# A change to a kernel

A Trainium2 kernel in raw Bass. Each change is traced through the code before it is run; then its result is given, and at the end why.

## The inputs

The reference program's inputs, by name, type and shape:

~~~text
x: float32 [4, 256, 256]
ctx_1024: float32 [4, 256, 128]
pos_1xS: int32 [1, 256]
mask_BxS_ik0: int32 [4, 256]
mask_BxS2_bk0: bool [4, 256]
L0_xattn_W_mem: float32 [256, 128]
L0_xattn_W_gate: float32 [256, 512]
L0_xattn_b_gate: float32 [256]
L0_xattn_norm_w: float32 [256]
L1_xattn_ln_in_w: float32 [256]
L1_xattn_ln_post_attn_w: float32 [256]
L1_xattn_ln_post_cross_w: float32 [256]
L1_xattn_v_qkv: float32 [256, 768]
L1_xattn_l_qkv: float32 [256, 768]
L1_xattn_v_dense: float32 [256, 256]
L1_xattn_l_dense: float32 [256, 256]
L1_xattn_cq_w: float32 [256, 128]
L1_xattn_ckv_w: float32 [128, 256]
L1_xattn_cdense_w: float32 [128, 256]
L1_xattn_v_gate: float32 [256, 688]
L1_xattn_v_up: float32 [256, 688]
L1_xattn_v_down: float32 [688, 256]
L1_xattn_l_gate: float32 [256, 688]
L1_xattn_l_up: float32 [256, 688]
L1_xattn_l_down: float32 [688, 256]
L2_xattn_ln_q_g: float32 [256]
L2_xattn_ln_q_b: float32 [256]
L2_xattn_Wq: float32 [256, 1024]
L2_xattn_Wkv: float32 [128, 2048]
L2_xattn_Wo: float32 [1024, 256]
L2_xattn_attn_gate: float32 [1]
L2_xattn_ln_ff_g: float32 [256]
L2_xattn_ln_ff_b: float32 [256]
L2_xattn_W1: float32 [256, 1024]
L2_xattn_W2: float32 [1024, 256]
L2_xattn_ff_gate: float32 [1]
L3_xattn_W_mem: float32 [256, 128]
L3_xattn_W_gate: float32 [256, 512]
L3_xattn_b_gate: float32 [256]
L3_xattn_norm_w: float32 [256]
~~~

## The kernel

This version passes the check below. Parts that the changes do not touch are left out, as marked.

~~~python
from contextlib import ExitStack
import numpy as np
import concourse.bass as bass
from concourse import mybir
F32 = mybir.dt.float32
F32R = mybir.dt.float32r
BF16 = mybir.dt.bfloat16
I32 = mybir.dt.int32
U8 = mybir.dt.uint8
ALU = mybir.AluOpType
# ... lines 11 to 20 stand in the diff
I_PAD = 768
IC = I_PAD // P
INNER = 1024
NC2 = INNER // P
BIG = 2.0 ** 100
SELF, CROSS, LATENT = range(3)
BLOCKS = [(SELF, 0, 16), (CROSS, 0, 16), (LATENT, 0, 8), (LATENT, 8, 8)]
HEAD_DIM = [16, 8, 64]
SCALE = [16 ** -0.5, 8 ** -0.5, 64 ** -0.5]
GROUP = [4, 8, 1]
# ... lines 31 to 34 left out
    at = [0]
# ... lines 36 to 60 left out
        self.sem, self.per_pass = sem, per_pass
    def at(self, it, k):
        return self.sem, it * self.per_pass + k
class Steps:
    def __init__(self, engine, raised, it):
        self.engine, self.raised, self.it, self.n = engine, raised, it, 0
    def done(self, instruction):
# ... lines 68 to 73 stand in the diff
        def sb(name, cols, dt=F32):
            return stack.enter_context(nc.sbuf_tensor(name, [P, cols], dt))
# ... lines 76 to 96 left out
        class Lane:
            def __init__(self, t):
# ... lines 99 to 103 left out
                self.ps = stack.enter_context(nc.psum_tensor(f"ps_{'AB'[t]}", [P, 4, 512], F32))
# ... lines 105 to 192 left out
            def values(self, a, h, kt):
                at = kt * VROW + V_PAD + h * P - HEAD_DIM[a] * (h % GROUP[a])
                return self.v[:, at:at + P]
# ... lines 196 to 204 stand in the diff
            at = j * PLACE_COLS + 32 * start
# ... lines 206 to 213 left out
        GROUP_BASE = [0, 4, 6]
        block = stack.enter_context(nc.Block())
        @block.sync
        def _(sp):
            for L in lanes:
                sp.sem_inc(L.out_in_dram.sem, 16)
            sp.dma_start(const[:], const_d).then_inc(const_in.sem, 16)
            sp.dma_start(constb[:], constb_d.bitcast(BF16)).then_inc(const_in.sem, 16)
            sp.dma_start(lanes[1].big[:, 0:T_END], trig_d).then_inc(const_in.sem, 16)
            sp.dma_start(vec[:], vec_d).then_inc(const_in.sem, 16)
            sp.dma_start(pos_i[:], pos_d.rearrange("a s -> (a s)").partition_broadcast(P))\
                .then_inc(const_in.sem, 16)
# ... lines 226 to 233 stand in the diff
                    sp.dma_start(L.xin[:], x_d[bass.ds(n, 1)].rearrange("a p n -> (a p) n"))\
                        .then_inc(L.inputs_in.sem, 16)
                    sp.dma_start(L.expert_i[:],
# ... lines 237 to 240 left out
                    sp.dma_start(L.keep_row[0:1, :], keep_row_d[bass.ds(n, 1)].bitcast(U8)).then_inc(L.inputs_in.sem, 16)
                sp.dma_start(attn_w[:], l1a_d).then_inc(weights_in["l1a"].sem, 16)
                sp.dma_start(ffn_w[:], l1m_d).then_inc(weights_in["l1m"].sem, 16)
# ... lines 244 to 265 stand in the diff
        @block.gpsimd
        def _(pool):
            def wait(sem, value):
                pool.wait_ge(sem, value)
                pool.sem_inc(pool_waits.sem, 1)
            with pool.Fori(0, PAIRS) as it:
                for L in lanes:
                    wait(L.out_in_dram.sem, it * 16 + 16)
                    nc.gpsimd.memset(L.max_rows[:], 0.0)
                    nc.gpsimd.memset(L.mask_row[:], 0.0).then_inc(L.rows_cleared.sem, 1)
                for L in lanes:
                    wait(*L.sq_ready.at(it, 1))
                    nc.gpsimd.memset(L.v[:], 0.0).then_inc(L.v_cleared.sem, 1)
                    wait(*L.v_cleared.at(it, 1))
# ... lines 280 to 282 left out
                for L in lanes:
                    wait(*L.pv_done.at(it, HEADS))
                    for kt in range(ST):
                        nc.gpsimd.memset(L.slots(kt, 8, 8), 0.0)
# ... lines 287 to 294 stand in the diff
        @block.tensor
        def _(pe):
# ... lines 297 to 299 left out
            for half, table in enumerate((T_COS, T_SIN)):
                for c in range(ST):
                    last = mm(lanes[0].half(0, half), lanes[1].big[:, table + c * P:table + (c + 1) * P],
# ... lines 303 to 310 stand in the diff
                        pe.wait_ge(weights_in["gm"].sem, it * 32 + 16 * (g + 1))
# ... lines 312 to 355 left out
                def sum_squares(L, n):
                    pe.wait_ge(*L.sq_ready.at(it, n + 1))
                    for c in range(DC):
                        last = mm(L.half(2, 0), ones, L.chunk(L.sq, c), start=(c == 0), stop=(c == DC - 1))
                    last.then_inc(L.sumsq_done.sem, 1)
                def layer_norm_sum(L, n):
                    pe.wait_ge(*L.added.at(it, 3 + n))
                    pe.wait_ge(*L.v_saved.at(it, 6))
                    for c in range(DC):
                        last = mm(L.half(3, 0), ones, L.chunk(L.x, c), start=(c == 0), stop=(c == DC - 1))
                    last.then_inc(L.sum_done.sem, 1)
                def self_qkv(L):
# ... lines 368 to 371 left out
                    for m in range(4):
                        for i, (at, src, c) in enumerate(parts):
                            last = mm(L.half(m // 2, m % 2), w(attn_w, at, c, m * P, (m + 1) * P, 3 * D),
# ... lines 375 to 385 stand in the diff
                        last = mm(L.half(m // 2, m % 2), rot, L.chunk(L.big, m), start=True, stop=True)
                    last.then_inc(L.rot_done.sem, 1)
                def stack_queries_and_keys(L, a):
# ... lines 389 to 409 left out
                def query(L, a, h):
                    tile = h % 8 // 2 if a == LATENT else h // SHARE[a]
                    return lambda lo, hi, part=0: L.chunk(L.q, 4 * part + tile, lo, hi)
                def scores_for_max(L, block):
                    a, h0, heads = BLOCKS[block]
# ... lines 415 to 419 left out
                    else:
                        pe.wait_ge(*L.q_ready.at(it, 4 + 2 * (a == CROSS)))
                    for h in range(heads):
                        pe.wait_ge(*L.key_ready.at(it, n0 + min(heads, max(
# ... lines 424 to 427 left out
                        for qt in range(ST):
# ... lines 429 to 431 left out
                            if a == SELF:
                                last = mm(L.half(bank, qt, qt * P, (qt + 1) * P), identb,
                                          constb[:, KB_CAUSAL:KB_CAUSAL + P], start=False, stop=True)
# ... lines 435 to 440 stand in the diff
                    pe.wait_ge(*L.max_ready.at(it, a * HEADS + h0 + heads))
                    turned = L.ps[0:32, 3, 0:P].bitcast(BF16)
                    for qt in range(ST):
                        last = nc.tensor.transpose(turned[:, qt * P:(qt + 1) * P],
                                                   L.max_parts[:, qt * 32:(qt + 1) * 32], identb)
                    last.then_inc(L.max_turned.sem, 1)
                def attend(L, block):
                    a, h0, heads = BLOCKS[block]
# ... lines 449 to 469 left out
                    def weigh(h):
# ... lines 471 to 475 left out
                        if h == 0:
                            pe.wait_ge(*L.v_saved.at(it, [1, 2, 6][a]))
                            if a > SELF:
                                pe.wait_ge(*L.v_resized.at(it, a))
                        for kt in range(ST):
                            lo = kt * P if a == SELF else 0
# ... lines 482 to 486 left out
                        last.then_inc(L.pv_done.sem, 1)
                    for h in range(heads + 1):
                        if h < heads:
# ... lines 490 to 495 stand in the diff
                        i = 0
# ... lines 497 to 501 left out
                    last.then_inc(L.added_done.sem, 1)
                def cross_qkv(L):
                    pe.wait_ge(*L.normed.at(it, 3))
# ... lines 505 to 513 left out
                def cross_dense(L):
                    pe.wait_ge(*L.head_out.at(it, GROUP_BASE[CROSS] + 2))
                    for m in range(DC):
                        last = mm(L.half(0, m), attn_w[:, A_CDENSE + m * P:A_CDENSE + (m + 1) * P],
                                  L.chunk(L.big2, 0), start=True, stop=True)
                    last.then_inc(L.added_done.sem, 1)
                def experts_up(L):
# ... lines 521 to 523 left out
                    for m in range(IC):
                        if m >= 4:
                            pe.wait_ge(*L.hidden.at(it, m - 3))
                        for half, (wv, wl) in enumerate(((M_VGATE, M_LGATE), (M_VUP, M_LUP))):
                            i = 0
                            for at, src in ((wv, L.xv), (wl, L.xl)):
                                for c in range(DC):
# ... lines 531 to 537 stand in the diff
                    for m in range(DC):
                        i = 0
                        for k in range(IC):
                            if m == 0:
                                pe.wait_ge(*L.hidden.at(it, max(k + 1, 4)))
                            for at, src in ((M_VDOWN, L.big), (M_LDOWN, L.big2)):
# ... lines 544 to 550 stand in the diff
                    pe.wait_ge(*L.added.at(it, 3))
                    for j in range(4):
                        kt, n = j // 2, j % 2
                        mm(L.ps[:, j, :], L.ctx[:, kt * P:(kt + 1) * P],
                           attn_w[:, Q_WKV + INNER + n * 512:Q_WKV + INNER + (n + 1) * 512],
                           start=True, stop=True).then_inc(L.v_done.sem, 1)
                def latent_k(L, half):
                    if half == 0:
                        pe.wait_ge(*L.v_saved.at(it, 4))
                    for m in range(4):
                        last = mm(L.half(m // 2, m % 2),
                                  attn_w[:, Q_WKV + (4 * half + m) * P:Q_WKV + (4 * half + m + 1) * P],
                                  L.ctx[:], start=True, stop=True)
                        if m % 2:
                            last.then_inc(L.k_done.sem, 1)
                def latent_q(L, half):
# ... lines 567 to 577 left out
                def latent_dense(L):
                    if L.t == 0:
                        pe.wait_ge(weights_in["l2f"].sem, it * 16 + 16)
                    pe.wait_ge(*L.head_out.at(it, GROUP_BASE[LATENT] + HEADS))
                    for m in range(DC):
                        for k in range(NC2):
                            last = mm(L.half(0, m), w(ffn_w, F_WO, k, m * P, (m + 1) * P, D),
                                      L.chunk(L.big2, k), start=(k == 0), stop=(k == NC2 - 1))
                    last.then_inc(L.added_done.sem, 1)
                def ffn_up(L):
                    pe.wait_ge(*L.normed.at(it, 6))
                    for m in range(NC2):
                        for c in range(DC):
                            last = mm(L.half(m // 2, m % 2), w(ffn_w, F_W1, c, m * P, (m + 1) * P, INNER),
# ... lines 592 to 597 stand in the diff
                            if m == 0 and k % 2 == 0:
# ... lines 599 to 605 stand in the diff
                def gated_memory(g):
                    each(memory_projection, g)
                    each(gm_scores, g)
# ... lines 609 to 648 stand in the diff
        def _(act):
# ... lines 650 to 655 left out
            fn(sin[:], lanes[0].half(0, 1), ACT.Copy).then_inc(trig_ready.sem, 1)
# ... lines 657 to 664 stand in the diff
                        fn(L.big2[:, j * 512:(j + 1) * 512], L.ps[:, j, :], ACT.Copy)\
                            .then_inc(L.mem_saved.sem, 1)
                def gm_exp(L, g):
                    act.wait_ge(*L.gm_max.at(it, g + 1))
                    for qt in range(ST):
                        fn(L.chunk(L.big, qt), L.half(2, qt), ACT.Exp, bias=L.stat[:, 2 + qt:3 + qt],
                           scale=D ** -0.5, accum_out=L.stat[:, 4 + qt:5 + qt]).then_inc(L.gm_exp.sem, 1)
                def gm_context_save(L, g):
                    act.wait_ge(*L.gm_context.at(it, g + 1))
                    fn(L.xv[:], L.ps[:, 0, :], ACT.Copy).then_inc(L.gm_context_saved.sem, 1)
# ... lines 675 to 680 left out
                def rstd(L, n):
                    eps = const[:, K_EPS + (n in (4, 5)):K_EPS + (n in (4, 5)) + 1]
                    act.wait_ge(*L.sumsq_done.at(it, n + 1))
                    step.done(fn(L.rstd[:], L.half(2, 0), ACT.Ln, bias=eps, scale=1.0 / D))
# ... lines 685 to 693 stand in the diff
                def cross_hi(L):
                    act.wait_ge(*L.cross_done.at(it, 1))
                    act.wait_ge(*L.scores_t.at(it, HEADS))
                    fn(L.parts[:, 0:512], L.ps[:, 0, :], ACT.Copy).then_inc(L.hi_ready.sem, 1)
                def stacked_queries(L, a):
                    n = 0 if a == SELF else 4
                    if a == CROSS:
                        act.wait_ge(*L.scores_t.at(it, HEADS))
                    for j in range(HEADS // SHARE[a] // 2):
                        act.wait_ge(*L.q_stacked.at(it, n + j + 1))
                        fn(L.q[:, j * 512:(j + 1) * 512], L.ps[:, j + (2 if a == CROSS else 0), :], ACT.Copy)\
                            .then_inc(L.q_ready.sem, 1)
                def latent_v_save(L):
# ... lines 707 to 714 stand in the diff
                def latent_q_hi(L, half):
                    if half == 0:
                        act.wait_ge(*L.scores_t.at(it, 2 * HEADS))
                    for j in range(2):
                        act.wait_ge(*L.q2_done.at(it, 2 * half + j + 1))
                        fn(L.q[:, j * 512:(j + 1) * 512], L.ps[:, 2 + j, :], ACT.Copy)\
                            .then_inc(L.q2_saved.sem, 1)
                def max_save(L, block):
# ... lines 723 to 733 left out
                def probabilities(L, block):
                    a, h0, heads = BLOCKS[block]
                    def exps(h):
# ... lines 737 to 745 left out
                        else:
                            lo = P if a == SELF else 0
                            last = fn(dst[:, lo:512], L.ps[:, h % 2, lo:512], ACT.Exp, scale=SCALE[a])
                        last.then_inc(L.probs_ready.sem, 1)
                    def reciprocals(g):
                        r = L.recip[0:64, (g % 2) * S:(g % 2 + 1) * S]
                        act.wait_ge(*L.pv_done.at(it, a * HEADS + (g + 1) * GROUP[a]))
                        if g >= 2:
                            act.wait_ge(*L.head_out.at(it, GROUP_BASE[a] + g - 1))
                        step.done(fn(r, L.ps[64:P, 2 + g % 2, 0:S], ACT.Ln))
                        fn(r, r, ACT.Exp, scale=-1.0).then_inc(L.recip_ready.sem, 1)
                    for h in range(heads + 1):
                        if h < heads:
# ... lines 759 to 764 stand in the diff
                        if m >= 2:
# ... lines 766 to 776 stand in the diff
                def log_exp_table():
                    nc.scalar.preload_act_table_set("natural_log_exp_and_others")
                def gated_memory(g):
                    each(memory_save, g)
                    each(gm_exp, g)
# ... lines 782 to 814 stand in the diff
            tt = nc.vector.tensor_tensor
# ... lines 816 to 824 left out
            def spread(row, n):
# ... lines 826 to 833 stand in the diff
                    tt(L.is_v[:, 0:S - 1], L.sq[:, 0:S - 1], L.sq[:, 1:S], ALU.mult)
                    nc.vector.memset(L.is_v[:, S - 1:S], 0.0)
                    ts(L.key_bias[:], L.keep_col[:], 0.0, -BIG * SCALE[LATENT], ALU.is_equal, ALU.mult)
# ... lines 837 to 840 left out
                def gm_max(L, g):
# ... lines 842 to 844 left out
                    ts(L.stat[:, 2:4], L.stat[:, 0:2], -D ** -0.5, None, ALU.mult).then_inc(L.gm_max.sem, 1)
# ... lines 846 to 894 left out
                def self_lo(L):
                    dve.wait_ge(*L.hi_ready.at(it, 1))
                    tt(L.parts[:, 1024:2048], L.big[:, 1024:2048], L.parts[:, 0:1024].bitcast(F32),
                       ALU.subtract).then_inc(L.lo_ready.sem, 1)
# ... lines 899 to 902 left out
                def stacked_keys(L, a):
                    n = 0 if a == SELF else 4
                    own = K_OWN16 if a == SELF else K_OWN8
                    for h in range(HEADS):
# ... lines 907 to 909 left out
                        if h == 8 and a == SELF:
                            dve.wait_ge(*L.k_stacked.at(it, 4))
# ... lines 912 to 917 stand in the diff
                        if h % 4 == 0:
                            dve.wait_ge(*L.k_done.at(it, 2 * half + h // 4 + 1))
                        src, mask = L.half(h // 4, h // 2 % 2), const[:, K_HALF + h % 2:K_HALF + h % 2 + 1]
# ... lines 921 to 926 stand in the diff
                        tt(L.q[:, 1024 + j * 512:1024 + (j + 1) * 512], L.ps[:, 2 + j, :],
                           L.q[:, j * 512:(j + 1) * 512].bitcast(F32), ALU.subtract).then_inc(L.q2_lo.sem, 1)
                def cross_values(L):
                    dve.wait_ge(*L.v_done.at(it, 2))
                    dve.wait_ge(*L.pv_done.at(it, HEADS))
# ... lines 932 to 936 left out
                def maxima(L, block):
                    a, h0, heads = BLOCKS[block]
                    mx = L.max[:, 0:ST * heads].rearrange("p (q h) -> p q h", q=ST)
                    for h in range(heads):
                        dve.wait_ge(*L.scores.at(it, a * HEADS + h0 + h + 1))
                        if a == SELF:
                            nc.vector.tensor_reduce(mx[:, 0:1, h], L.ps[:, h % 4, 0:P], AX.X, ALU.max)
                            last = nc.vector.tensor_reduce(mx[:, 1:2, h], L.ps[:, h % 4, S:2 * S], AX.X, ALU.max)
                        else:
# ... lines 946 to 951 stand in the diff
                    step.done(nc.vector.tensor_copy(parts[:, :, 0, :], mx))
# ... lines 953 to 963 stand in the diff
                def add(L, n):
                    dve.wait_ge(*L.added_done.at(it, n + 1))
# ... lines 966 to 969 left out
                    else:
                        if n == 3:
                            dve.wait_ge(tanh_ready.sem, 1)
                        last = stt(out=x, in0=src, scalar=tanh_gates[:, n - 3:n - 2], in1=x,
                                   op0=ALU.mult, op1=ALU.add)
                    last.then_inc(L.added.sem, 1)
                    dve.wait_ge(*L.added.at(it, n + 1))
                def hidden(L):
                    for m in range(IC):
                        dve.wait_ge(*L.silu_ready.at(it, m + 1))
                        s = L.probs[:, (m % 2) * 512:(m % 2) * 512 + S]
                        h = L.probs[:, (m % 2) * 512 + S:(m % 2) * 512 + 2 * S]
# ... lines 982 to 987 stand in the diff
                        last = stt(out=L.chunk(L.xl, c), in0=L.half(3, 0), scalar=-1.0 / D, in1=L.chunk(L.x, c),
                                   op0=ALU.mult, op1=ALU.add)
                    step.done(last)
                    square(L, L.xl)
                def each(stage, *args):
                    for L in lanes:
                        stage(L, *args)
# ... lines 995 to 1003 left out
                for L in lanes:
                    if L.t == 0:
# ... lines 1006 to 1054 stand in the diff
                assert step.n == vec_step.per_pass, step.n
# ... lines 1056 to 1069 left out
    for at, table in ((T_COS, np.cos(emb)), (T_SIN, np.sin(emb))):
# ... lines 1071 to 1094 left out
def kernel(**inputs):
# ... lines 1096 to 1105 left out
    def pack(*parts):
        return np.ascontiguousarray(np.concatenate(parts, axis=1))
    one = "L1_xattn_"
# ... lines 1109 to 1122 stand in the diff
                    a[one + "cdense_w"]),
        "l1m": pack(*[chunks(padded(a[one + n], D, I_PAD)) for n in ("v_gate", "l_gate", "v_up", "l_up")]),
# ... lines 1125 to 1132 left out
    }
# ... lines 1134 to 1141 stand in the diff
~~~

## The check

Each version is built for the chip and then run in the instruction-level simulator with its race detector on. The run must end, and the outputs must be finite and agree with the reference within bounds. A version can fail by a data race, a semaphore race, a deadlock, NaN or inf, wrong values, a read of memory that it has not written, or a refusal by the build. The simulator fills memory that was never written with NaN and refuses most reads of bytes that still belong to an earlier tile.

## Change 1, to the kernel above

~~~diff
--- before.py
+++ after.py
@@ -11,10 +11,10 @@
 ACT = mybir.ActivationFunctionType
 AX = mybir.AxisListType
 P = 128
-B, S, D = 4, 256, 256
+BATCH, S, D = 4, 256, 256
 C = 128
 LANES = 2
-PAIRS = B // LANES
+PAIRS = BATCH // LANES
 DC = D // P
 ST = S // P
 HEADS = 16
@@ -68,6 +68,15 @@
         self.n += 1
         instruction.then_inc(self.raised.sem, 1)
         self.engine.wait_ge(*self.raised.at(self.it, self.n))
+def alternate(first, second, rate=1):
+    for _ in first:
+        for _ in range(rate):
+            next(second, None)
+    for _ in second:
+        pass
+def alone(stage):
+    for _ in stage:
+        pass
 def build(nc, x_d, ctx_d, pos_d, expert_d, keep_row_d, keep_col_d, gm_d, l1a_d, l1m_d, l1d_d, l2q_d, l2f_d,
           vec_d, const_d, constb_d, trig_d, out_d):
     with ExitStack() as stack:
@@ -196,9 +205,9 @@
             def slots(self, kt, lo, width):
                 at = kt * VROW + V_PAD
                 return self.v[:, at:at + HEADS * P].rearrange("p (h c) -> p h c", c=P)[:, :, lo:lo + width]
-        lanes = [Lane(t) for t in range(LANES)]
+        lanes = A, B = [Lane(t) for t in range(LANES)]
         pos_i = lanes[0].xv[:, 0:S].bitcast(I32)
-        down_w = lanes[0].v
+        down_w = lanes[1].v
         def w(tile, at, chunk, lo, hi, width):
             return tile[:, at + chunk * width + lo:at + chunk * width + hi]
         def stack_place(start, j):
@@ -226,8 +235,6 @@
             sp.dma_start(gm_w[:], gm_d[0]).then_inc(weights_in["gm"].sem, 16)
             with sp.Fori(0, PAIRS) as it:
                 for L in lanes:
-                    for M in lanes:
-                        sp.wait_ge(M.out_in_dram.sem, it * 16 + 16)
                     n = it * LANES + L.t
                     sp.dma_start(L.ctx[:], ctx_d[bass.ds(n, 1)].rearrange("a p n -> (a p) n"))\
                         .then_inc(L.inputs_in.sem, 16)
@@ -244,22 +251,17 @@
                 for L in lanes:
                     sp.wait_ge(*L.gate_done.at(it, 1))
                 sp.dma_start(gm_w[:], gm_d[1]).then_inc(weights_in["gm"].sem, 16)
-                sp.wait_ge(*lanes[0].pv_done.at(it, 2 * HEADS))
+                sp.wait_ge(*lanes[1].pv_done.at(it, 2 * HEADS))
                 sp.dma_start(down_w[:, 0:M_DOWN_END], l1d_d).then_inc(weights_in["l1d"].sem, 16)
                 for L in lanes:
                     sp.wait_ge(*L.added_done.at(it, 2))
                 sp.dma_start(attn_w[:, 0:Q_END], l2q_d).then_inc(weights_in["l2q"].sem, 16)
                 for L in lanes:
-                    sp.wait_ge(*L.added_done.at(it, 3))
+                    sp.wait_ge(*L.up_done.at(it, IC))
                 sp.dma_start(ffn_w[:, 0:F_END], l2f_d).then_inc(weights_in["l2f"].sem, 16)
                 for L in lanes:
                     sp.wait_ge(*L.gate_done.at(it, 2))
                 sp.dma_start(gm_w[:], gm_d[0]).then_inc(weights_in["gm"].sem, 16)
-                for L in lanes:
-                    sp.wait_ge(*L.normed.at(it, 7))
-                    n = it * LANES + L.t
-                    sp.dma_start(out_d[bass.ds(n, 1)].rearrange("a p n -> (a p) n"), L.xn[:])\
-                        .then_inc(L.out_in_dram.sem, 16)
             sp.wait_ge(weights_in["gm"].sem, 16 + PAIRS * 32)
             for L in lanes:
                 sp.wait_ge(L.out_in_dram.sem, 16 + PAIRS * 16)
@@ -287,8 +289,10 @@
                         last = nc.gpsimd.memset(L.slots(kt, 72, 8), 0.0)
                     last.then_inc(L.v_resized.sem, 1)
                 for L in lanes:
-                    for M in lanes:
-                        wait(*M.added_done.at(it, 3))
+                    wait(*L.pv_done.at(it, 2 * HEADS))
+                    if L.t == 1:
+                        for M in lanes:
+                            wait(*M.added_done.at(it, 3))
                     for kt in range(ST):
                         last = nc.gpsimd.memset(L.slots(kt, 64, HEAD_DIM[LATENT]), 1.0)
                     last.then_inc(L.v_resized.sem, 1)
@@ -303,8 +307,6 @@
                               lanes[0].chunk(lanes[0].big, c), start=(c == 0), stop=(c == ST - 1))
             last.then_inc(trig_done.sem, 1)
             with pe.Fori(0, PAIRS) as it:
-                for L in lanes:
-                    pe.wait_ge(L.out_in_dram.sem, it * 16 + 16)
                 pe.wait_ge(trig_ready.sem, 1)
                 def memory_projection(L, g):
                     if L.t == 0:
@@ -375,11 +377,14 @@
                                       L.chunk(src, c), start=(i == 0), stop=(i == 3))
                         if m % 2:
                             last.then_inc(L.qk_done.sem, 1)
+                        yield
                     for kt in range(ST):
                         for i, (at, src, c) in enumerate(parts):
                             last = mm(L.half(3, kt), L.chunk(src, c, kt * P, (kt + 1) * P),
                                       w(attn_w, at, c, 2 * D, 3 * D, 3 * D), start=(i == 0), stop=(i == 3))
-                    last.then_inc(L.v_done.sem, 1)
+                        if kt == ST - 1:
+                            last.then_inc(L.v_done.sem, 1)
+                        yield
                 def rotate_halves(L):
                     pe.wait_ge(*L.qk_saved.at(it, 2))
                     for m in range(4):
@@ -435,6 +440,7 @@
                             elif a == LATENT:
                                 last = mm(L.half(bank, qt), onerow, L.mask_row[:], start=False, stop=True)
                         last.then_inc(L.scores.sem, 1)
+                        yield
                 def turn_max(L, block):
                     a, h0, heads = BLOCKS[block]
                     pe.wait_ge(*L.max_split.at(it, block + 1))
@@ -490,6 +496,7 @@
                             scores(h)
                         if h >= 1:
                             weigh(h - 1)
+                        yield
                 def self_dense(L):
                     pe.wait_ge(*L.split.at(it, 2))
                     for m in range(DC):
@@ -531,7 +538,9 @@
                                     last = mm(L.half(m % 4, half), w(ffn_w, at, c, m * P, (m + 1) * P, I_PAD),
                                               L.chunk(src, c), start=(i == 0), stop=(i == 3))
                                     i += 1
-                        last.then_inc(L.up_done.sem, 1)
+                            if half:
+                                last.then_inc(L.up_done.sem, 1)
+                            yield
                 def experts_down(L):
                     if L.t == 0:
                         pe.wait_ge(weights_in["l1d"].sem, it * 16 + 16)
@@ -544,7 +553,9 @@
                                 last = mm(L.half(2 + m, 0), w(down_w, at, k, m * P, (m + 1) * P, D),
                                           L.chunk(src, k), start=(i == 0), stop=(i == 2 * IC - 1))
                                 i += 1
-                    last.then_inc(L.added_done.sem, 1)
+                            if m == DC - 1 and k == IC - 1:
+                                last.then_inc(L.added_done.sem, 1)
+                            yield
                 def latent_v(L):
                     if L.t == 0:
                         pe.wait_ge(weights_in["l2q"].sem, it * 16 + 16)
@@ -592,6 +603,7 @@
                                       L.chunk(L.xn, c), start=(c == 0), stop=(c == DC - 1))
                         if m % 2:
                             last.then_inc(L.w1_done.sem, 1)
+                            yield
                 def ffn_down(L):
                     for m in range(DC):
                         for k in range(NC2):
@@ -599,7 +611,10 @@
                                 pe.wait_ge(*L.gelu_ready.at(it, k // 2 + 1))
                             last = mm(L.half(0, m), w(ffn_w, F_W2, k, m * P, (m + 1) * P, D),
                                       L.chunk(L.big, k), start=(k == 0), stop=(k == NC2 - 1))
-                    last.then_inc(L.added_done.sem, 1)
+                            if m == DC - 1 and k == NC2 - 1:
+                                last.then_inc(L.added_done.sem, 1)
+                            if k % 4 == 3:
+                                yield
                 def each(stage, *args):
                     for L in lanes:
                         stage(L, *args)
@@ -609,40 +624,83 @@
                     each(gm_turn, g)
                     each(gm_context, g)
                     each(gm_gate, g)
+                def to_self(L):
+                    rotate_halves(L)
+                    yield
+                    yield
+                    stack_queries_and_keys(L, SELF)
+                    for _ in range(1 + HEADS):
+                        yield
+                    yield from scores_for_max(L, 0)
+                    turn_max(L, 0)
+                def to_cross(L):
+                    self_dense(L)
+                    yield
+                    sum_squares(L, 2)
+                    yield
+                    yield
+                    cross_qkv(L)
+                    yield
+                    stack_queries_and_keys(L, CROSS)
+                    for _ in range(1 + HEADS):
+                        yield
+                    yield from scores_for_max(L, 1)
+                    turn_max(L, 1)
+                def to_experts(L):
+                    cross_dense(L)
+                    yield
+                    sum_squares(L, 3)
+                    yield
+                def to_latent(L):
+                    latent_v(L)
+                    yield
+                    layer_norm_sum(L, 0)
+                    yield
+                    sum_squares(L, 4)
+                    yield
+                    yield from to_latent_half(L, 0)
+                def to_latent_half(L, half):
+                    latent_k(L, half)
+                    yield
+                    latent_q(L, half)
+                    yield
+                    for _ in range(8):
+                        yield
+                    yield from scores_for_max(L, 2 + half)
+                    turn_max(L, 2 + half)
+                def to_ffn(L):
+                    latent_dense(L)
+                    yield
+                    layer_norm_sum(L, 1)
+                    yield
+                    sum_squares(L, 5)
+                    yield
+                def experts(L):
+                    yield from experts_up(L)
+                    yield from experts_down(L)
+                def feed_forward(L):
+                    yield from ffn_up(L)
+                    yield from ffn_down(L)
+                def first_norm(L):
+                    sum_squares(L, 1)
+                    yield
                 gated_memory(0)
                 each(sum_squares, 0)
-                each(sum_squares, 1)
-                each(self_qkv)
-                each(rotate_halves)
-                each(stack_queries_and_keys, SELF)
-                each(scores_for_max, 0)
-                each(turn_max, 0)
-                each(attend, 0)
-                each(self_dense)
-                each(sum_squares, 2)
-                each(cross_qkv)
-                each(stack_queries_and_keys, CROSS)
-                each(scores_for_max, 1)
-                each(turn_max, 1)
-                each(attend, 1)
-                each(cross_dense)
-                each(sum_squares, 3)
-                each(experts_up)
-                each(experts_down)
-                each(latent_v)
-                each(layer_norm_sum, 0)
-                each(sum_squares, 4)
-                for half in range(2):
-                    each(latent_k, half)
-                    each(latent_q, half)
-                    each(scores_for_max, 2 + half)
-                    each(turn_max, 2 + half)
-                    each(attend, 2 + half)
-                each(latent_dense)
-                each(layer_norm_sum, 1)
-                each(sum_squares, 5)
-                each(ffn_up)
-                each(ffn_down)
+                sum_squares(A, 1)
+                alternate(self_qkv(A), first_norm(B))
+                alternate(self_qkv(B), to_self(A))
+                alternate(attend(A, 0), to_self(B), 2)
+                alternate(attend(B, 0), to_cross(A), 2)
+                alternate(attend(A, 1), to_cross(B), 2)
+                alternate(attend(B, 1), to_experts(A))
+                alternate(experts(A), to_experts(B))
+                alternate(experts(B), to_latent(A), 2)
+                alternate(attend(A, 2), to_latent(B), 3)
+                alternate(attend(B, 2), to_latent_half(A, 1), 3)
+                alternate(attend(A, 3), to_latent_half(B, 1), 3)
+                alternate(attend(B, 3), to_ffn(A))
+                alternate(feed_forward(A), to_ffn(B))
+                alone(feed_forward(B))
                 gated_memory(1)
                 each(sum_squares, 6)
         @block.scalar
@@ -657,8 +715,6 @@
             with act.Fori(0, PAIRS) as it:
                 step = Steps(act, act_step, it)
                 nc.scalar.preload_act_table_set("natural_log_exp_and_others")
-                for L in lanes:
-                    act.wait_ge(L.out_in_dram.sem, it * 16 + 16)
                 def memory_save(L, g):
                     for j in range(2):
                         act.wait_ge(*L.mem_done.at(it, 2 * g + j + 1))
@@ -685,9 +741,13 @@
                     fn(L.rstd[:], L.rstd[:], ACT.Exp, scale=-0.5).then_inc(L.rstd_ready.sem, 1)
                 def qk_save(L):
                     for j in range(2):
+                        yield
                         act.wait_ge(*L.qk_done.at(it, j + 1))
                         fn(L.big[:, j * 512:(j + 1) * 512], L.ps[:, j, :], ACT.Copy)\
                             .then_inc(L.qk_saved.sem, 1)
+                        yield
+                    yield
+                    yield
                 def self_hi(L):
                     act.wait_ge(*L.rotated.at(it, 1))
                     fn(L.parts[:, 0:1024], L.big[:, 1024:2048], ACT.Copy).then_inc(L.hi_ready.sem, 1)
@@ -707,8 +767,7 @@
                     for j in range(4):
                         kt, n = j // 2, j % 2
                         act.wait_ge(*L.v_done.at(it, 3 + j))
-                        for M in lanes:
-                            act.wait_ge(*M.added_done.at(it, 3))
+                        act.wait_ge(*L.v_resized.at(it, 2))
                         fn(L.slots(kt, 0, 64)[:, n * 8:n * 8 + 8, :],
                            L.ps[:, j, :].rearrange("p (h d) -> p h d", h=8), ACT.Copy)\
                             .then_inc(L.v_saved.sem, 1)
@@ -759,6 +818,7 @@
                             exps(h)
                         if h >= 1 and h % GROUP[a] == 0:
                             reciprocals((h0 + h) // GROUP[a] - 1)
+                        yield
                 def silu(L):
                     for m in range(IC):
                         act.wait_ge(*L.up_done.at(it, m + 1))
@@ -766,11 +826,14 @@
                             act.wait_ge(*L.hidden.at(it, m - 1))
                         fn(L.probs[:, (m % 2) * 512:(m % 2) * 512 + S], L.half(m % 4, 0), ACT.Silu)\
                             .then_inc(L.silu_ready.sem, 1)
+                        yield
+                        yield
                 def gelu(L):
                     for j in range(4):
                         act.wait_ge(*L.w1_done.at(it, j + 1))
                         fn(L.big[:, j * 512:(j + 1) * 512], L.ps[:, j, :], ACT.Gelu)\
                             .then_inc(L.gelu_ready.sem, 1)
+                        yield
                 def each(stage, *args):
                     for L in lanes:
                         stage(L, *args)
@@ -782,33 +845,85 @@
                     each(gm_context_save, g)
                     each(gm_sigmoid, g)
                     log_exp_table()
+                def to_self(L):
+                    yield
+                    self_hi(L)
+                    yield
+                    stacked_queries(L, SELF)
+                    for _ in range(1 + 2 * HEADS):
+                        yield
+                    max_save(L, 0)
+                def to_cross(L):
+                    yield
+                    rstd(L, 2)
+                    yield
+                    yield
+                    cross_hi(L)
+                    yield
+                    stacked_queries(L, CROSS)
+                    for _ in range(1 + 2 * HEADS):
+                        yield
+                    max_save(L, 1)
+                def to_experts(L):
+                    yield
+                    rstd(L, 3)
+                    yield
+                def to_latent(L):
+                    latent_v_save(L)
+                    yield
+                    yield
+                    rstd(L, 4)
+                    yield
+                    yield from to_latent_half(L, 0)
+                def to_latent_half(L, half):
+                    yield
+                    latent_q_hi(L, half)
+                    yield
+                    for _ in range(16):
+                        yield
+                    max_save(L, 2 + half)
+                def to_ffn(L):
+                    yield
+                    yield
+                    rstd(L, 5)
+                    yield
+                def experts(L):
+                    yield from silu(L)
+                    for _ in range(2 * IC):
+                        yield
+                def feed_forward(L):
+                    yield from gelu(L)
+                    for _ in range(4):
+                        yield
+                def first_norm(L):
+                    rstd(L, 1)
+                    yield
                 gated_memory(0)
                 each(rstd, 0)
-                each(rstd, 1)
-                each(qk_save)
-                each(self_hi)
-                each(stacked_queries, SELF)
-                each(max_save, 0)
-                each(probabilities, 0)
-                each(rstd, 2)
-                each(cross_hi)
-                each(stacked_queries, CROSS)
-                each(max_save, 1)
-                each(probabilities, 1)
-                each(rstd, 3)
-                each(silu)
+                rstd(A, 1)
+                alternate(qk_save(A), first_norm(B))
+                alternate(qk_save(B), to_self(A))
+                alternate(probabilities(A, 0), to_self(B), 2)
+                alternate(probabilities(B, 0), to_cross(A), 2)
+                alternate(probabilities(A, 1), to_cross(B), 2)
+                alternate(probabilities(B, 1), to_experts(A))
+                alternate(experts(A), to_experts(B))
+                alternate(experts(B), to_latent(A), 2)
                 log_exp_table()
-                each(latent_v_save)
-                each(rstd, 4)
-                for half in range(2):
-                    each(latent_q_hi, half)
-                    each(max_save, 2 + half)
-                    each(probabilities, 2 + half)
-                each(rstd, 5)
-                each(gelu)
+                alternate(probabilities(A, 2), to_latent(B), 3)
+                alternate(probabilities(B, 2), to_latent_half(A, 1), 3)
+                alternate(probabilities(A, 3), to_latent_half(B, 1), 3)
+                alternate(probabilities(B, 3), to_ffn(A))
+                alternate(feed_forward(A), to_ffn(B))
+                alone(feed_forward(B))
                 log_exp_table()
                 gated_memory(1)
                 each(rstd, 6)
+                for L in lanes:
+                    act.wait_ge(*L.normed.at(it, 7))
+                    n = it * LANES + L.t
+                    act.dma_start(out_d[bass.ds(n, 1)].rearrange("a p n -> (a p) n"), L.xn[:])\
+                        .then_inc(L.out_in_dram.sem, 16)
                 assert step.n == act_step.per_pass, step.n
         @block.vector
         def _(dve):
@@ -826,8 +941,6 @@
                 return row.unsqueeze(1).to_broadcast([P, n, S])
             with dve.Fori(0, PAIRS) as it:
                 step = Steps(dve, vec_step, it)
-                for L in lanes:
-                    dve.wait_ge(L.out_in_dram.sem, it * 16 + 16)
                 def masks(L):
                     dve.wait_ge(L.inputs_in.sem, it * 80 + 80)
                     step.done(ts(L.sq[:, 0:S], L.expert_i[:], 1.0, None, ALU.is_equal))
@@ -912,6 +1025,7 @@
                         mask, maxima = own + h % SHARE[a], K_SEL + h
                         ts(L.chunk(L.kz, h), L.half(t // 2, t % 2), const[:, mask:mask + 1],
                            const[:, maxima:maxima + 1], ALU.mult, ALU.add).then_inc(L.key_ready.sem, 1)
+                        yield
                 def latent_keys(L, half):
                     dve.wait_ge(*L.scores_t.at(it, 2 * HEADS + 8 * half))
                     for h in range(8):
@@ -921,6 +1035,7 @@
                         step.done(ts(L.chunk(L.kz, h), src, mask, None, ALU.mult))
                         stt(out=L.chunk(L.kz, 8 + h), in0=src, scalar=mask, in1=L.chunk(L.kz, h).bitcast(F32),
                             op0=ALU.mult, op1=ALU.subtract).then_inc(L.key_ready.sem, 1)
+                        yield
                 def latent_q_lo(L, half):
                     for j in range(2):
                         dve.wait_ge(*L.q2_saved.at(it, 2 * half + j + 1))
@@ -946,6 +1061,7 @@
                             last = nc.vector.tensor_reduce(mx[:, :, h], L.ps[:, h % 4, :].rearrange(
                                 "p (q k) -> p q k", q=ST), AX.X, ALU.max)
                         last.then_inc(L.max_ready.sem, 1)
+                        yield
                     dve.wait_ge(*L.max_ready.at(it, a * HEADS + h0 + heads))
                     parts = L.max_parts[:].rearrange("p (q r) -> p q r", q=ST)[:, :, 0:2 * heads]\
                         .rearrange("p q (n h) -> p q n h", n=2)
@@ -953,11 +1069,14 @@
                     tt(parts[:, :, 1, :], mx, parts[:, :, 0, :], ALU.subtract).then_inc(L.max_split.sem, 1)
                 def head_outputs(L, block):
                     a, h0, heads = BLOCKS[block]
-                    for g in range(h0 // GROUP[a], (h0 + heads) // GROUP[a]):
-                        dve.wait_ge(*L.recip_ready.at(it, GROUP_BASE[a] + g + 1))
-                        lo = 64 * (g % 2)
-                        tt(L.big2[lo:lo + 64, (g // 2) * S:(g // 2 + 1) * S], L.ps[0:64, 2 + g % 2, 0:S],
-                           L.recip[0:64, (g % 2) * S:(g % 2 + 1) * S], ALU.mult).then_inc(L.head_out.sem, 1)
+                    for h in range(heads + 1):
+                        if h >= 1 and h % GROUP[a] == 0:
+                            g = (h0 + h) // GROUP[a] - 1
+                            dve.wait_ge(*L.recip_ready.at(it, GROUP_BASE[a] + g + 1))
+                            lo = 64 * (g % 2)
+                            tt(L.big2[lo:lo + 64, (g // 2) * S:(g // 2 + 1) * S], L.ps[0:64, 2 + g % 2, 0:S],
+                               L.recip[0:64, (g % 2) * S:(g % 2 + 1) * S], ALU.mult).then_inc(L.head_out.sem, 1)
+                        yield
                 def split_context(L):
                     dve.wait_ge(*L.head_out.at(it, 4))
                     split(L, L.big2[:, 0:512])
@@ -982,6 +1101,8 @@
                         step.done(tt(h, L.half(m % 4, 1), s, ALU.mult))
                         step.done(tt(L.chunk(L.big, m), h, L.is_v[:], ALU.mult))
                         tt(L.chunk(L.big2, m), h, L.chunk(L.big, m), ALU.subtract).then_inc(L.hidden.sem, 1)
+                        yield
+                        yield
                 def centre(L, n):
                     dve.wait_ge(*L.sum_done.at(it, n + 1))
                     for c in range(DC):
@@ -1006,49 +1127,87 @@
                         dve.wait_ge(trig_ready.sem, 1)
                     normalise(L, 0, L.xl, L.x, "L0_xattn_norm_w")
                     square(L, L.x)
-                for L in lanes:
+                def first_norm(L):
                     normalise(L, 1, L.x, L.xn, "L1_xattn_ln_in_w")
                     split(L, L.xn[:])
-                for L in lanes:
+                    yield
+                def values_of_self(L):
+                    for _ in range(6):
+                        yield
+                def to_self(L):
                     self_values(L)
                     rotate(L)
-                each(self_lo)
-                each(stacked_keys, SELF)
-                each(maxima, 0)
-                each(head_outputs, 0)
-                each(split_context)
-                for L in lanes:
+                    yield
+                    self_lo(L)
+                    yield
+                    yield
+                    yield from stacked_keys(L, SELF)
+                    yield from maxima(L, 0)
+                def to_cross(L):
+                    split_context(L)
                     add(L, 0)
+                    yield
                     square(L, L.x)
-                for L in lanes:
+                    yield
                     normalise(L, 2, L.x, L.xn, "L1_xattn_ln_post_cross_w")
-                for L in lanes:
+                    yield
                     cross_lo(L)
                     cross_values(L)
-                each(stacked_keys, CROSS)
-                each(maxima, 1)
-                each(head_outputs, 1)
-                for L in lanes:
+                    yield
+                    yield
+                    yield from stacked_keys(L, CROSS)
+                    yield from maxima(L, 1)
+                def to_experts(L):
                     add(L, 1)
                     square(L, L.x)
-                for L in lanes:
+                    yield
                     normalise(L, 3, L.x, L.xn, "L1_xattn_ln_post_attn_w")
                     split(L, L.xn[:])
-                each(hidden)
-                each(add, 2)
-                each(centre, 0)
-                for L in lanes:
+                    yield
+                def to_latent(L):
+                    add(L, 2)
+                    yield
+                    centre(L, 0)
+                    yield
                     normalise(L, 4, L.xl, L.xn, "L2_xattn_ln_q_g", "L2_xattn_ln_q_b")
-                for half in range(2):
-                    each(latent_keys, half)
-                    each(latent_q_lo, half)
-                    each(maxima, 2 + half)
-                    each(head_outputs, 2 + half)
-                each(add, 3)
-                each(centre, 1)
-                for L in lanes:
+                    yield
+                    yield from to_latent_half(L, 0)
+                def to_latent_half(L, half):
+                    yield
+                    yield
+                    yield from latent_keys(L, half)
+                    latent_q_lo(L, half)
+                    yield from maxima(L, 2 + half)
+                def to_ffn(L):
+                    add(L, 3)
+                    yield
+                    centre(L, 1)
+                    yield
                     normalise(L, 5, L.xl, L.xn, "L2_xattn_ln_ff_g", "L2_xattn_ln_ff_b")
-                each(add, 4)
+                    yield
+                def experts(L):
+                    yield from hidden(L)
+                    for _ in range(2 * IC):
+                        yield
+                def feed_forward(L):
+                    for _ in range(8):
+                        yield
+                    add(L, 4)
+                alone(first_norm(A))
+                alternate(values_of_self(A), first_norm(B))
+                alternate(values_of_self(B), to_self(A))
+                alternate(head_outputs(A, 0), to_self(B), 2)
+                alternate(head_outputs(B, 0), to_cross(A), 2)
+                alternate(head_outputs(A, 1), to_cross(B), 2)
+                alternate(head_outputs(B, 1), to_experts(A))
+                alternate(experts(A), to_experts(B))
+                alternate(experts(B), to_latent(A), 2)
+                alternate(head_outputs(A, 2), to_latent(B), 3)
+                alternate(head_outputs(B, 2), to_latent_half(A, 1), 3)
+                alternate(head_outputs(A, 3), to_latent_half(B, 1), 3)
+                alternate(head_outputs(B, 3), to_ffn(A))
+                alternate(feed_forward(A), to_ffn(B))
+                alone(feed_forward(B))
                 gated_memory(1)
                 for L in lanes:
                     normalise(L, 6, L.xl, L.xn, "L3_xattn_norm_w")
@@ -1109,14 +1268,14 @@
     two = "L2_xattn_"
     const, constb, trig = tables()
     arrays = {
-        "x": np.ascontiguousarray(a["x"].transpose(0, 2, 1).reshape(B, DC, P, S)
-                                  .transpose(0, 2, 1, 3).reshape(B, P, DC * S)),
+        "x": np.ascontiguousarray(a["x"].transpose(0, 2, 1).reshape(BATCH, DC, P, S)
+                                  .transpose(0, 2, 1, 3).reshape(BATCH, P, DC * S)),
         "ctx": np.ascontiguousarray(a["ctx_1024"].transpose(0, 2, 1)),
         "pos": np.ascontiguousarray(a["pos_1xS"]),
         "expert": np.ascontiguousarray(a["mask_BxS_ik0"]),
         "keep_row": np.ascontiguousarray(a["mask_BxS2_bk0"]).view(np.uint32),
         "keep_col": np.ascontiguousarray(
-            a["mask_BxS2_bk0"].reshape(B, ST, P).transpose(0, 2, 1)).reshape(B, S).view(np.uint32),
+            a["mask_BxS2_bk0"].reshape(BATCH, ST, P).transpose(0, 2, 1)).reshape(BATCH, S).view(np.uint32),
         "gm": np.stack([pack(a[f"L{n}_xattn_W_mem"].T, chunks(a[f"L{n}_xattn_W_gate"].T)) for n in (0, 3)]),
         "l1a": pack(chunks(a[one + "v_qkv"]), chunks(a[one + "l_qkv"]), chunks(a[one + "v_dense"]),
                     chunks(a[one + "l_dense"]), chunks(a[one + "cq_w"]), a[one + "ckv_w"],
@@ -1134,8 +1293,8 @@
     nc = _bacc.Bacc("TRN2", target_bir_lowering=False, num_devices=1)
     args = [nc.dram_tensor(f"in_{n}", v.shape, mybir.dt.from_np(v.dtype), kind="ExternalInput").ap()
             for n, v in arrays.items()]
-    args.append(nc.dram_tensor("out_0", (B, P, DC * S), F32, kind="ExternalOutput").ap())
+    args.append(nc.dram_tensor("out_0", (BATCH, P, DC * S), F32, kind="ExternalOutput").ap())
     build(nc, *args)
     r = _run(nc, [{f"in_{n}": v for n, v in arrays.items()}], core_ids=[0])
     got = r.results[0]["out_0"]
-    return got.reshape(B, P, DC, S).transpose(0, 3, 2, 1).reshape(B, S, D)
+    return got.reshape(BATCH, P, DC, S).transpose(0, 3, 2, 1).reshape(BATCH, S, D)
~~~

### Trace

1. The hunks in order.
 - `B` becomes `BATCH`; helpers `alternate` and `alone` are added.
 - `lanes = A, B = [...]` names the lanes; `down_w` moves from lane 0's `v` to lane 1's.
 - sync: input loads lose the `out_in_dram` waits; l1d waits on lane 1's `pv_done`; l2f waits on `up_done` IC; the output DMA moves to `act`.
 - gpsimd: the second `v_resized` waits on `pv_done` 2*HEADS, and for lane 1 also on both lanes' `added_done` 3.
 - tensor, scalar, vector: `out_in_dram` waits go, stages become generators, and the two lanes are interleaved phase by phase. `latent_v_save` waits on `v_resized` 2. `head_outputs` runs over heads.
 - host: `BATCH` in the shapes.

2. Names. `lanes = A, B = [Lane(t) ...]` binds `lanes` to the list and unpacks two lanes, as LANES is 2. Printed uses of batch `B` are renamed. Does any converted generator remain under `each(...)`, where its body would never run? `self_qkv`, `scores_for_max`, `attend`, `experts_up`, `experts_down`, `ffn_up`, `ffn_down`, `qk_save`, `probabilities`, `silu`, `gelu`, `stacked_keys`, `latent_keys`, `maxima`, `head_outputs` and `hidden` are all driven by `yield from`, `alternate` or `alone`. None is dropped.

3. `down_w` in lane 1's `v`. The load waits on `lanes[1].pv_done` 32, so cross attention of lane 1 has read `v`. The last read is `experts_down` of both lanes; gpsimd waits for `M.added_done.at(it, 3)` of both before its lane 1 memset, and `latent_v_save` waits on `v_resized` 2 behind that. Lane 0's `v` has no weights any more and waits on its own `pv_done` 32. Both are ordered.

4. l2f into `ffn_w` after `up_done` 6 of both lanes: `experts_up` reads `ffn_w`, `experts_down` reads `down_w`. `up_done` now rises under `if half:`, once per m, 6 a pass, matching `at(it, IC)`. TensorE matmuls complete in program order by the Trainium skill's TensorE page, so the increment on the last one covers the earlier reads.

5. Removed `out_in_dram` waits. gpsimd still waits on them before clearing `mask_row` and raising `rows_cleared`. Who waits on `rows_cleared` is left out, so whether the next pass's write of `L.xn` is held behind the output DMA is not shown. The sync engine reaches pass 1 only after `gate_done` 2, when PE has issued and finished the last weight reads. What `L.xin` aliases is left out too.

6. PSUM. Each lane has its own `ps` of 4 banks, so interleaving two lanes puts their groups in different banks. `experts_down` and `ffn_down` yield in mid-accumulation, but only the other lane's matmuls come between. No `first_mm` of one lane reaches the other's bank.

7. The interleaving can create cyclic waits, so each phase is walked. `alternate` advances `first` to its first yield, then steps `second` rate times. In `alternate(self_qkv(B), to_self(A))`, PE issues m=0 of B, then `rotate_halves(A)`, needing `qk_saved` 2 of A, saved in the phase before. After m=2 it stacks A; that needs `self_hi(A)`, which ACT runs after B's `qk_done` 1, raised at m=1. No cycle.

8. `attend(A, 0)` with `to_self(B)`, rate 2. PE steps of B: n1 rotate, n3 stack, n20 to n35 scores, n36 `turn_max`. DVE: n1 rotate, n2 `self_lo`, n4 to n19 keys, n20 to n35 maxima. ACT: n2 `self_hi`, n3 queries, n36 `max_save`. Group 0 of A ends at h=4 on all three, between n8 and n9. Aligned. `to_cross`: PE n1 dense, n2 squares, n4 qkv, n5 stack, n22 scores; DVE n1 add, n2 square, n3 normalise, n4 `cross_lo`, n6 keys, n22 maxima; ACT n2 `rstd`, n4 `cross_hi`, n5 queries. Also aligned.

9. `alternate(experts(A), to_experts(B))`. PE: A m=0 half 0, then `cross_dense(B)` (waits only on `head_out` of B, raised in the phase before), then A m=0 half 1 with `up_done` 1, then `sum_squares(B, 3)`. DVE: `hidden(A)` m=0, then `add(B, 1)`. `cross_dense(B)` does not need anything DVE does after `hidden(A)` m=0, so this phase moves.

10. `alternate(experts(B), to_latent(A), 2)`. Does the same position hold? PE's `yield` stands in the `for half` body, so the first yield comes after m=0, half 0, before `up_done` of B has risen once. The next step is `latent_v(A)`: the l2q wait, satisfiable as both `added_done` 2 are issued, then `pe.wait_ge(*L.added.at(it, 3))` for A.

11. Who raises A's `added` to 3? `add(L, n)` raises it by one per call. `add(A, 0)` is in `to_cross(A)`, `add(A, 1)` in `to_experts(A)`, so A stands at 2. The third is `add(A, 2)`, first line of vector's `to_latent(A)`. Vector's `experts(A)` contains only `hidden` and empty yields, so nothing adds earlier.

12. Where is vector at that point? Its `experts(B)` starts with `hidden(B)`: m=0 does `dve.wait_ge(*L.silu_ready.at(it, m + 1))` before its first yield, hence before `add(A, 2)`. `silu_ready` 1 of B comes from `silu(B)`, m=0, which first does `act.wait_ge(*L.up_done.at(it, m + 1))`, B's `up_done` 1. That is raised by the last matmul of m=0, half 1 on PE.

13. The ring: PE holds at `added` 3 of A before B's half 1; DVE holds at `silu_ready` 1 of B before `add(A, 2)`; ACT holds at `up_done` 1 of B. Could anything get past? Each engine's wait stands in its own instruction stream, and a wait holds what follows it there. Pass 0 has no earlier counts to satisfy them: B's `up_done` is 0. Would rate 2 change it? Both steps come after half 0, and the first is already `latent_v(A)`. Lines 521-523 can only add waits ahead, and raise nothing for B's m=0 half 1.

14. Remaining phases, briefly. `feed_forward(A)` with `to_ffn(B)`: vector's first side is eight empty yields, so it reaches `add(B, 3)` freely. The final `act` output DMAs wait on `normed` 7.

15. Weighing: the aliasing and the `out_in_dram` chain of step 5 stay unseen and would matter only at the pass boundary. The ring of step 13 is met in pass 0 on every schedule. The forecast is a hang among PE, ACT and DVE at the start of lane B's experts.

Verdict before the run: it deadlocks (chance of passing: 4 in 100).

### Result

The version deadlocked.

~~~text
DeadlockException: Deadlock detected!
simulate(): machine quiescent with 23 timeline(s) still parked — deadlock:
  Core 0: PE waits for DVE, DVE waits for ACT, ACT waits for PE.
  The program has branches, so an instruction said to be still to come may never run.
  Core 0: PE is stuck at I-1537 (Matmult, kernel.py:565): added_A (Sem166) is 2 and must be >= 3. DVE I-4070 (TensorTensor, kernel.py:1088) adds 1 on each pass of its loop, and DVE is stuck in that loop at I-4364; 4 more instructions would add to it.
  Core 0: DVE is stuck at I-4364 (TensorTensor, kernel.py:1101): silu_ready_B (Sem226) is 0 and must be >= 1. ACT I-3110 (Activation, kernel.py:827) would add 1, but ACT is stuck at it; 5 more instructions would add to it.
  Core 0: ACT is stuck at I-3110 (Activation, kernel.py:827): up_done_B (Sem225) is 
~~~

## Trying a fix

Steps 12 and 13 found this ring: PE holds at `added_A` 2 of 3, DVE at `silu_ready_B` 0 of 1, ACT at `up_done_B`, where the message is cut. The repair below lets lane A's first steps pass before `silu` and `hidden` wait, `latent_v_save` among them.

~~~diff
--- before.py
+++ after.py
@@ -822,4 +822,5 @@
                 def silu(L):
                     for m in range(IC):
+                        yield
                         act.wait_ge(*L.up_done.at(it, m + 1))
                         if m >= 2:
@@ -827,5 +828,4 @@
                         fn(L.probs[:, (m % 2) * 512:(m % 2) * 512 + S], L.half(m % 4, 0), ACT.Silu)\
                             .then_inc(L.silu_ready.sem, 1)
-                        yield
                         yield
                 def gelu(L):
@@ -1096,4 +1096,5 @@
                 def hidden(L):
                     for m in range(IC):
+                        yield
                         dve.wait_ge(*L.silu_ready.at(it, m + 1))
                         s = L.probs[:, (m % 2) * 512:(m % 2) * 512 + S]
@@ -1102,5 +1103,4 @@
                         step.done(tt(L.chunk(L.big, m), h, L.is_v[:], ALU.mult))
                         tt(L.chunk(L.big2, m), h, L.chunk(L.big, m), ALU.subtract).then_inc(L.hidden.sem, 1)
-                        yield
                         yield
                 def centre(L, n):
~~~

The first yield of `silu` and `hidden` now stands level with PE's half 0, so `add(A, 2)` and `latent_v_save(A)` run before the waits that need B's half 1. The number of yields per m stays two, so later positions hold, and the `Steps` counts do not change. `layer_norm_sum(A, 0)` gets its `v_saved` 6 as well. The removed `out_in_dram` waits, resting on left-out lines, could still give a race at the pass boundary. Chance of passing: 79 in 100.

The patched version passed the check.

The run confirms that the ring is gone and that the pass boundary, which the forecast doubted, gives no fault under the check; the patched version was not run on a chip. The patch cures the fault and keeps the interleaving. It gives up the old place of `silu` and `hidden`, now one step later in both experts phases. A single yield per m in `experts_up`, after the increment of `up_done`, may be another place; it was not run. The moves of `silu` and of `hidden` were not tested apart.

## Why change 1 failed

In-order waits in each stream decide the case: a producer that yields before its increment cannot be met by a consumer that waits before its own yield, if the stage in between needs work that the consumer does only after that wait. This follows from the code and the message. Before the change, PE, ACT and DVE each finished the experts of both lanes before any latent stage.

A chip would hang too (not run): the Trainium skill's page on debugging hangs lists an unsatisfiable set of semaphore waits as a cause, and no engine can pass its wait.

The trace in hindsight. The forecast was right, and steps 10 to 13 decided it. The yield counts of step 8 recount correctly. Step 7 says that each phase is walked, but the steps leave some out, among them the three phases at rate 3; the patched version passed the check with them. Step 13 leaned on left-out lines inside `experts_up`; PE being stuck at the `added_A` wait settles that they do not stop it earlier. The trace did not mention a second need: `layer_norm_sum(A, 0)` also waits for `v_saved` 6 from ACT, before PE reaches B's half 1, so moving `hidden` alone would leave a ring through `silu`. The doubt of step 5, the pass boundary, is not settled by the failing run; the patched version leaves those lines alone and passed the check.

To carry over. When stages of two lanes are interleaved by generators on several in-order engines, place each engine's first wait against the yields of the others: where a producer yields before its increment and the stage run at that yield needs work that a consumer does only after its wait for the increment, either the increment must come before that stage or the consumer must do that work before its wait.
